# Conditioned transformer block: masked attention, adapter feed-forward and grid stencil

A Trainium2 kernel in raw Bass, and a series of changes to it. Each change is traced through the code, then its result is given.

The kernel runs setup, attention, feed-forward and stencil phases, each with its own instruction queue per engine, and the engines meet only through semaphores. In attention every queue loops over the B batches and walks 64 units per batch, one head and one 128-row query tile each, over a ring of eight `probs` tiles that the sync queue fills with bias. Projections pass as numbered jobs through two `ps_m` banks, handed over by `job_filled` and `job_taken`. Each query and key projection is split into hi and lo parts, which sync-queue copies stack along the rows of `q_stack` and `k_stack`, so that one matmul sums the partial products. The gpsimd queue adds the mask, forms the residual and modulates the next batch, while the vector and scalar queues do normalisation, softmax and the emptying of PSUM.

## The inputs

The reference program's inputs, by name, type and shape:

~~~text
x: float32 [8, 512, 512]
condB_theta: float32 [8]
condB_phi: float32 [8]
itok_B_34_63: int32 [8]
fside_Bx16xSxS_0: float32 [8, 16, 512, 512]
itok_B_0_15: int32 [8]
condB_dt: float32 [8]
mask_Bx1xSxS_bk0: bool [8, 1, 512, 512]
L1_cond_W_ada: float32 [512, 1024]
L1_cond_b_ada: float32 [1024]
L1_cond_Wq: float32 [512, 512]
L1_cond_bq: float32 [512]
L1_cond_Wk: float32 [512, 512]
L1_cond_bk: float32 [512]
L1_cond_Wv: float32 [512, 512]
L1_cond_bv: float32 [512]
L1_cond_Wo: float32 [512, 512]
L1_cond_bo: float32 [512]
L1_cond_W1: float32 [512, 2048]
L1_cond_b1: float32 [2048]
L1_cond_W2: float32 [2048, 512]
L1_cond_b2: float32 [512]
L1_cond_g2: float32 [512]
L1_cond_beta2: float32 [512]
L2_cond_down_W: float32 [128, 512]
L2_cond_down_b: float32 [128]
L2_cond_up_W: float32 [512, 128]
L2_cond_up_b: float32 [512]
L2_cond_expert_W: float32 [16, 128, 128]
L2_cond_expert_b: float32 [16, 128]
L2_cond_domain_emb: float32 [16, 128]
L2_cond_ln_gamma: float32 [512]
L2_cond_ln_beta: float32 [512]
L3_cond_A_grid: float32 [2, 512, 512]
L3_cond_B_grid: float32 [3, 512, 512]
~~~

## The kernel

This version passes the check below. Parts that the changes do not touch are left out, as marked.

~~~python
import math
from contextlib import ExitStack
import concourse.bass as bass
import concourse.mybir as mybir
from concourse.alu_op_type import AluOpType as ALU
ACT = mybir.ActivationFunctionType
F32 = mybir.dt.float32
F32R = mybir.dt.float32r
BF16 = mybir.dt.bfloat16
I32 = mybir.dt.int32
U8 = mybir.dt.uint8
P = 128
S = 512
D = 512
T = S // P
DT = D // P
HEADS = 16
DH = D // HEADS
GH = P // DH
GROUPS = HEADS // GH
STEPS = GROUPS * T
UNITS = STEPS * GH
FF = 2048
FT = FF // P
ADP = 128
EXPERTS = 16
MASKED = -1.0e30
EPS = 1e-5
HALF = D // 2
COND = 2 * D + 4
START = 1
TWO_PI_A = 6.28125
TWO_PI_B = 0.00193500518798828125
TWO_PI_C = 2 * math.pi - TWO_PI_A - TWO_PI_B
ROUND = 1.5 * 2.0 ** 23
PI_IN = 3.1415925
def apart(engine, passed):
    engine.sem_inc(passed, 1)
def identity(nc, pool, ident, zeroed):
# ... lines 40 to 43 left out
def setup(nc, a, cond_dram, bias_dram):
    B = a["x"].shape[0]
    with ExitStack() as ctx:
        def sb(name, shape, dt=F32):
            return ctx.enter_context(nc.sbuf_tensor("su_" + name, shape, dt))
        def sem(name):
            return ctx.enter_context(nc.semaphore("su_" + name))
# ... lines 51 to 66 left out
        ps_t = ctx.enter_context(nc.psum_tensor("su_ps_t", [P, 512], F32))
        ps_c = ctx.enter_context(nc.psum_tensor("su_ps_c", [P, 2, 512], F32))
        ps_b = ctx.enter_context(nc.psum_tensor("su_ps_b", [P, 512], F32))
# ... lines 70 to 73 left out
        SMALL = 7
        with nc.Block() as block:
            @block.sync
            def _(sp):
                sp.dma_start(step_i[:, :], a["itok_B_34_63"].rearrange("(b o) -> b o", o=1)).then_inc(small_in, 16)
                sp.dma_start(freqs[:, :], a["freqs"].partition_broadcast(B)).then_inc(small_in, 16)
                for c in range(2):
                    sp.dma_start(angle[:, c, HALF:HALF + 1], a["condB_theta"].rearrange("(b o) -> b o", o=1)).then_inc(small_in, 16)
                    sp.dma_start(angle[:, c, HALF + 1:HALF + 2], a["condB_phi"].rearrange("(b o) -> b o", o=1)).then_inc(small_in, 16)
                sp.dma_start(b_ada[:, :], a["L1_cond_b_ada"].partition_broadcast(B)).then_inc(small_in, 16)
                sp.dma_start(w_ada[:, :, :], a["L1_cond_W_ada"].rearrange("(t p) n -> p t n", p=P)).then_inc(wada_in, 16)
                sp.dma_start(wo[:, :, :], a["L1_cond_Wo"].rearrange("(t p) n -> p t n", p=P)).then_inc(wo_in, 16)
                sp.dma_start(bv[:, :], a["L1_cond_bv"].rearrange("(t p) -> p t", p=P), allow_slow_non_contiguous=True).then_inc(wo_in, 16)
                sp.dma_start(bo[:, :], a["L1_cond_bo"].partition_broadcast(P)).then_inc(wo_in, 16)
                sp.wait_ge(rows_done, 2)
                sp.dma_start(cond_dram, cond[:, :]).then_inc(stored, 16)
                sp.dma_start(bias_dram, bias[:, :]).then_inc(stored, 16)
                sp.wait_ge(stored, 32)
            @block.gpsimd
            def _(pool):
                identity(nc, pool, ident, zeroed).then_inc(ident_made, 1)
            @block.vector
            def _(dve):
                done = [0]
                def then(ins):
                    ins.then_inc(chain, 1)
                    done[0] += 1
                    dve.wait_ge(chain, done[0])
                v = nc.vector
                dve.wait_ge(small_in, 16 * SMALL)
                then(v.tensor_copy(step_x[:, 0:1], step_i[:, :]))
                then(v.tensor_scalar(step_x[:, 1:2], step_x[:, 0:1], 40.0, None, ALU.mult))
                for c in range(2):
                    then(v.tensor_scalar(angle[:, c, 0:HALF], freqs[:, :], step_x[:, 1:2], None, ALU.mult))
                for c in range(2):
                    then(v.tensor_scalar(turns[:, c, :], angle[:, c, :], 1 / (2 * math.pi), 0.25 * c, ALU.mult, ALU.add))
                then(v.tensor_scalar(turns[:, :, :], turns[:, :, :], ROUND, None, ALU.add))
                then(v.tensor_scalar(turns[:, :, :], turns[:, :, :], ROUND, None, ALU.subtract))
                for part in (TWO_PI_A, TWO_PI_B, TWO_PI_C):
                    then(v.scalar_tensor_tensor(angle[:, :, :], turns[:, :, :], -part, angle[:, :, :], ALU.mult, ALU.add))
                then(v.tensor_scalar(angle[:, 1, :], angle[:, 1, :], math.pi / 2, None, ALU.add))
                then(v.tensor_scalar(angle[:, :, :], angle[:, :, :], PI_IN, -PI_IN, ALU.min, ALU.max))
                dve.wait_ge(turned, 1)
                v.tensor_copy(silu_t[:, :, :].rearrange("p t b -> p (t b)"), ps_t[:, 0:DT * B]).then_inc(turned_out, 1)
                dve.wait_ge(cond_mm, 1)
                v.tensor_tensor(cond[:, 0:2 * D].rearrange("b (c n) -> b c n", c=2), ps_c[0:B, :, :],
                                b_ada[:, :].rearrange("b (c n) -> b c n", c=2), ALU.add).then_inc(chain, 1)
                dve.wait_ge(chain, done[0] + 1)
                v.tensor_scalar(cond[:, 0:D], cond[:, 0:D], 1.0, None, ALU.add).then_inc(chain, 1)
                v.tensor_copy(cond[:, 2 * D:2 * D + 4].rearrange("b (c n) -> b c n", c=2),
                              waves[:, :, HALF:HALF + 2]).then_inc(rows_done, 1)
                dve.wait_ge(bias_mm, 1)
                v.tensor_tensor(bias[:, :], ps_b[:, :], bo[:, :], ALU.add).then_inc(rows_done, 1)
                done_chain = done[0]
            @block.scalar
            def _(act):
                act.wait_ge(chain, 13)
                nc.scalar.activation(waves[:, :, :], angle[:, :, :], ACT.Sin).then_inc(waved, 1)
                act.wait_ge(waved, 1)
                nc.scalar.activation(silu[:, :].rearrange("b (c n) -> b c n", c=2), waves[:, :, 0:HALF],
                                     ACT.Silu).then_inc(waved, 1)
            @block.tensor
            def _(pe):
                pe.wait_ge(ident_made, 1)
                pe.wait_ge(waved, 2)
                for t in range(DT):
                    last = nc.tensor.transpose(ps_t[:, t * B:(t + 1) * B], silu[:, t * P:(t + 1) * P], ident[0:B, 0:B])
                last.then_inc(turned, 1)
                pe.wait_ge(turned_out, 1)
                pe.wait_ge(wada_in, 16)
                for c in range(2):
                    for t in range(DT):
                        last = nc.tensor.matmul(ps_c[0:B, c, :], silu_t[:, t, :], w_ada[:, t, c * D:(c + 1) * D],
                                                start=(t == 0), stop=(t == DT - 1))
                last.then_inc(cond_mm, 1)
                pe.wait_ge(wo_in, 48)
                for t in range(DT):
                    last = nc.tensor.matmul(ps_b[:, :], bv[:, t:t + 1].to_broadcast([P, P]), wo[:, t, :],
                                            start=(t == 0), stop=(t == DT - 1))
                last.then_inc(bias_mm, 1)
def attention(nc, a, cond_dram, bias_dram, x1_dram):
    B = a["x"].shape[0]
    with ExitStack() as ctx:
        def sb(name, shape, dt=F32):
            return ctx.enter_context(nc.sbuf_tensor("at_" + name, shape, dt))
        def sem(name):
            return ctx.enter_context(nc.semaphore("at_" + name))
        def bank(name):
            return ctx.enter_context(nc.psum_tensor("at_" + name, [P, 512], F32))
        ident = sb("ident", [P, P])
        split = [[sb(f"{n}_{part}", [P, DT, D], F32R) for part in ("hi", "lo")] for n in ("wq", "wk", "wv")]
        wq, wk, wv = split
        wo = sb("wo", [P, DT, D])
        bq_raw, bq, bk = sb("bq_raw", [P, GROUPS]), sb("bq", [P, GROUPS]), sb("bk", [P, GROUPS])
        bo = sb("bo", [P, D])
        power, eps = sb("power", [P, T]), sb("eps", [P, T])
        x_in = sb("x_in", [P, T, D])
        cond = sb("cond", [P, COND])
        rot_a, rot_b = sb("rot_a", [P, D]), sb("rot_b", [P, D])
        stats = sb("stats", [P, T, 6])
        moments = sb("moments", [P, T, 2])
        rstd = sb("rstd", [P, T])
        xn = x_in
        residual = sb("residual", [P, T, D])
        mask_in = sb("mask_in", [P, T, S], U8)
        masked_add = sb("masked_add", [P, T, S], BF16)
        xt = [sb(f"xt_{part}", [P, DT, S], F32R) for part in ("hi", "lo")]
        v_sb = sb("v_sb", [P, T, D])
        q_parts = [sb(f"q_{part}", [P, S], F32R) for part in ("hi", "lo")]
        k_parts = [sb(f"k_{part}", [P, S], F32R) for part in ("hi", "lo")]
        KR = 3 * DH
        q_stack = [sb(f"q_stack{i}", [KR, GH, S], F32R) for i in range(2)]
        k_stack = [sb(f"k_stack{i}", [KR, GH, S], F32R) for i in range(2)]
        RING = 8
        passed = ctx.enter_context(nc.semaphore("at_passed"))
        probs = [sb(f"probs{i}", [P, S]) for i in range(RING)]
        probs_t = [sb(f"probs_t{i}", [P, GH, T, P]) for i in range(2)]
        neg_max = [sb(f"neg_max{i}", [P, GH]) for i in range(2)]
        sums = [sb(f"sums{i}", [P, GH]) for i in range(2)]
        spoilt = [sb(f"spoilt{i}", [P, GH]) for i in range(2)]
        recip = [sb(f"recip{i}", [P, GH]) for i in range(2)]
        recip_b = [sb(f"recip_b{i}", [P, P]) for i in range(2)]
        ctx_t = sb("ctx_t", [P, GROUPS, S])
        ps_s = [bank(f"ps_s{i}") for i in range(2)]
        ps_p = [bank(f"ps_p{i}") for i in range(2)]
        ps_x = [bank(f"ps_x{i}") for i in range(2)]
        ps_m = [bank(f"ps_m{i}") for i in range(2)]
        weights_in, zeroed, ident_made, consts = sem("weights_in"), sem("zeroed"), sem("ident_made"), sem("consts")
        x_landed, cond_landed, mask_landed = sem("x_landed"), sem("cond_landed"), sem("mask_landed")
        bias_landed = [sem(f"bias_landed{i}") for i in range(RING)]
        mask_made, bias_masked = sem("mask_made"), sem("bias_masked")
        norm_chain, rstd_made, xn_ready, residual_made = sem("norm_chain"), sem("rstd_made"), sem("xn_ready"), sem("residual_made")
        mod_chain = sem("mod_chain")
        rounded, weights_split = sem("rounded"), sem("weights_split")
        stacked = [sem(f"stacked{i}") for i in range(2)]
        job_filled = [sem(f"job_filled{i}") for i in range(2)]
        job_taken = [sem(f"job_taken{i}") for i in range(2)]
        scores_ready, scores_biased, probs_ready = sem("scores_ready"), sem("scores_biased"), sem("probs_ready")
        probs_turned = sem("probs_turned")
        turned_taken = [sem(f"turned_taken{i}") for i in range(2)]
        recip_made, recip_ready, recip_spread, recip_copied = sem("recip_made"), sem("recip_ready"), sem("recip_spread"), sem("recip_copied")
        spoil_chain = sem("spoil_chain")
        ctx_ready, ctx_taken, x1_made, x1_stored = sem("ctx_ready"), sem("ctx_taken"), sem("x1_made"), sem("x1_stored")
        JOBS = 4 + T + 2 * GROUPS + T
        NJ = JOBS // 2
        JOB_X, JOB_QK, JOB_V, JOB_O = 0, DT, DT + 2, DT + T + 2 * GROUPS
        PARTS = DT + 2 * GROUPS
        STACKS = 16 * 3 * GH
        MOD = 2 * T
        NORM = 8 + 3 * T
        bias_dram_tiles = a["fside_Bx16xSxS_0"].rearrange("b h (p t) k -> b h t p k", t=T)
        def job_q(g):
            return JOB_QK if g == 0 else JOB_V + T + 2 * (g - 1)
        def slot_q(g):
            return (g - 1) * T * GH + 4
        def slot_o(j):
            return (STEPS - T + j + 3) * GH
        with nc.Block() as block:
            @block.sync
            def _(sp):
                for counted in [*job_taken, *turned_taken, *stacked, x1_stored, mod_chain, norm_chain]:
                    sp.sem_inc(counted, START)
                def next_inputs(n):
                    sp.dma_start(x_in[:, :, :], a["x"][n].rearrange("(p t) d -> p t d", t=T)).then_inc(x_landed, 16)
                    sp.dma_start(cond[:, :], cond_dram[n].partition_broadcast(P)).then_inc(cond_landed, 16)
                    sp.dma_start(mask_in[:, :, :], a["mask_Bx1xSxS_bk0"][n, 0].rearrange("(p t) k -> p t k", t=T)).then_inc(mask_landed, 16)
                def stack(b, g, h, which):
                    job = job_q(g) + which
                    parts, out, order = ((q_parts, q_stack, (0, 0, 1)), (k_parts, k_stack, (0, 1, 0)))[which]
                    if h == 0:
                        sp.wait_ge(job_taken[job % 2], START + NJ * b + job // 2 + 1)
                        apart(sp, passed)
                    for row, part in enumerate(order):
                        sp.dma_start(out[g % 2][row * DH:(row + 1) * DH, h, :].bitcast(F32),
                                     parts[part][h * DH:(h + 1) * DH, :].bitcast(F32)).then_inc(stacked[which], 16)
                next_inputs(0)
                for w, n in ((residual, "Wq"), (ctx_t, "Wk"), (v_sb, "Wv"), (wo, "Wo")):
                    sp.dma_start(w[:, :, :], a["L1_cond_" + n].rearrange("(t p) n -> p t n", p=P)).then_inc(weights_in, 16)
                sp.dma_start(bq_raw[:, :], a["L1_cond_bq"].rearrange("(t p) -> p t", p=P), allow_slow_non_contiguous=True).then_inc(weights_in, 16)
                sp.dma_start(bk[:, :], a["L1_cond_bk"].rearrange("(t p) -> p t", p=P), allow_slow_non_contiguous=True).then_inc(weights_in, 16)
                sp.dma_start(bo[:, :], bias_dram).then_inc(weights_in, 16)
                with sp.Fori(0, B) as b:
                    following = sp.snap((b + 1) % B)
                    for u in range(UNITS):
                        s, h = u // GH, u % GH
                        for g in range(GROUPS):
                            for which in range(2):
                                first = slot_q(g) + 7 + 5 * which if g else 4 * which
                                if first <= u < first + GH:
                                    stack(b, g, u - first, which)
                        if u == 16:
                            sp.wait_ge(residual_made, T * b + T)
                            apart(sp, passed)
                            sp.wait_ge(mask_made, b + 1)
                            apart(sp, passed)
                            next_inputs(following)
                        sp.wait_ge(probs_turned, UNITS * b + u + 1)
                        apart(sp, passed)
                        sp.dma_start(probs[u % RING][:, :], bias_dram_tiles[b, (s // T) * GH + h, s % T]).then_inc(bias_landed[u % RING], 16)
                sp.wait_ge(x1_stored, START + 16 * B)
            @block.gpsimd
            def _(pool):
                g_ = nc.gpsimd
                identity(nc, pool, ident, zeroed).then_inc(ident_made, 1)
                g_.memset(power[:, :], -0.5).then_inc(ident_made, 1)
                g_.memset(eps[:, :], EPS).then_inc(ident_made, 1)
                def inverse_deviation(n):
                    pool.wait_ge(norm_chain, START + NORM * n + 8 + 2 * T)
# ... lines 282 to 285 left out
                def modulate(n, t):
                    if t == 0:
                        pool.wait_ge(norm_chain, START + NORM * n + NORM)
                        pool.wait_ge(rstd_made, n + 1)
                    g_.tensor_tensor(xn[:, t, :], xn[:, t, :], cond[:, 0:D], ALU.mult).then_inc(mod_chain, 1)
                    pool.wait_ge(mod_chain, START + MOD * n + 2 + 2 * t)
                    g_.tensor_tensor(xn[:, t, :], xn[:, t, :], cond[:, D:2 * D],
                                     ALU.add).then_inc(xn_ready if t == T - 1 else mod_chain, 1)
                def mask_unit(b, u):
                    if u == 0:
                        pool.wait_ge(mask_made, b + 1)
                    pool.wait_ge(bias_landed[u % RING], 16 * (UNITS // RING) * b + 16 * (u // RING + 1))
                    g_.tensor_tensor(probs[u % RING][:, :], probs[u % RING][:, :], masked_add[:, (u // GH) % T, :],
                                     ALU.add).then_inc(bias_masked, 1)
                def residual_of(b, t):
                    if t == 0:
                        pool.wait_ge(x1_stored, START + 16 * b)
                    g_.tensor_tensor(residual[:, t, :], xn[:, t, :], bo[:, :], ALU.add).then_inc(residual_made, 1)
                pool.wait_ge(ident_made, 3)
                inverse_deviation(0)
                for t in range(T):
                    modulate(0, t)
                pool.wait_ge(weights_in, 16 * 7)
                pool.wait_ge(weights_split, 6)
                with pool.Fori(0, B) as b:
                    for u in range(UNITS):
                        mask_unit(b, u)
                        if 6 <= u < 6 + T:
                            residual_of(b, u - 6)
                        if u == 42:
                            inverse_deviation(b + 1)
                        if u >= 53 and (u - 53) % 3 == 0 and (u - 53) // 3 < T:
                            modulate(b + 1, (u - 53) // 3)
            def norm_steps(dve, v, n):
# ... lines 320 to 323 left out
                def ready():
                    dve.wait_ge(norm_chain, START + NORM * n + k[0])
# ... lines 326 to 328 left out
                for c in range(2):
                    first, second = x4[:, :, 2 * c], x4[:, :, 2 * c + 1]
                    ready()
                    if c == 0:
                        dve.wait_ge(x_landed, 16 * n + 16)
                        dve.wait_ge(cond_landed, 16 * n + 16)
                    link(v.tensor_scalar(rot_a[:, :], second, sin[:, c:c + 1], None, ALU.mult))
                    yield
                    link(v.tensor_scalar(rot_b[:, :], first, sin[:, c:c + 1], None, ALU.mult))
                    yield
                    ready()
                    link(v.scalar_tensor_tensor(y4[:, :, 2 * c], first, cos[:, c:c + 1], rot_a[:, :], ALU.mult, ALU.add))
                    yield
                    link(v.scalar_tensor_tensor(y4[:, :, 2 * c + 1], second, cos[:, c:c + 1], rot_b[:, :], ALU.mult, ALU.subtract))
                    yield
                ready()
                for t in range(T):
                    link(v.bn_stats(stats[:, t, :], xn[:, t, :]))
                    yield
                ready()
                apart(dve, passed)
                for t in range(T):
                    link(v.bn_aggr(moments[:, t, :], stats[:, t, :]))
                for _ in range(8):
                    yield
                dve.wait_ge(rstd_made, n + 1)
                ready()
                for t in range(T):
                    link(v.tensor_scalar(xn[:, t, :], xn[:, t, :], moments[:, t, 0:1], rstd[:, t:t + 1],
                                         ALU.subtract, ALU.mult))
                    yield
            @block.vector
            def _(dve):
                v = nc.vector
                dve.sem_inc(ctx_taken, 2)
                for _ in norm_steps(dve, v, 0):
                    pass
                dve.wait_ge(weights_in, 16 * 7)
                v.tensor_scalar(bq[:, :], bq_raw[:, :], DH ** -0.5, None, ALU.mult).then_inc(consts, 1)
                v.tensor_scalar(residual[:, :, :], residual[:, :, :], DH ** -0.5, None, ALU.mult).then_inc(consts, 1)
                dve.wait_ge(consts, 2)
                for k, (raw, (hi, lo)) in enumerate(zip((residual, ctx_t, v_sb), split)):
                    v.tensor_copy(hi[:, :, :], raw[:, :, :]).then_inc(weights_split, 1)
                    dve.wait_ge(weights_split, 2 * k + 1)
                    v.tensor_tensor(lo[:, :, :], raw[:, :, :], hi[:, :, :].bitcast(F32), ALU.subtract).then_inc(weights_split, 1)
                dve.wait_ge(weights_split, 6)
                def take_job(b, job, out, add=None):
                    i = job % 2
                    dve.wait_ge(job_filled[i], NJ * b + job // 2 + 1)
                    if add is not None:
                        v.tensor_tensor(out, ps_m[i][:, :], add, ALU.add).then_inc(job_taken[i], 1)
                    else:
                        v.tensor_copy(out, ps_m[i][:, :]).then_inc(job_taken[i], 1)
                def take_rest(b, job, part, hi, lo, bias=None):
                    dve.wait_ge(rounded, PARTS * b + part + 1)
                    i = job % 2
                    if bias is None:
                        v.tensor_tensor(lo, ps_m[i][:, :], hi.bitcast(F32), ALU.subtract).then_inc(job_taken[i], 1)
                    else:
                        v.scalar_tensor_tensor(lo, ps_m[i][:, :], bias, hi.bitcast(F32), ALU.add,
                                               ALU.subtract).then_inc(job_taken[i], 1)
                def rest_q(b, g):
                    take_rest(b, job_q(g), DT + 2 * g, q_parts[0][:, :], q_parts[1][:, :], bq[:, g:g + 1])
                def rest_k(b, g):
                    take_rest(b, job_q(g) + 1, DT + 2 * g + 1, k_parts[0][:, :], k_parts[1][:, :], bk[:, g:g + 1])
                def bias_and_max(b, u):
                    s, h = u // GH, u % GH
                    dve.wait_ge(scores_ready, UNITS * b + u + 1)
                    dve.wait_ge(bias_masked, UNITS * b + u + 1)
                    apart(dve, passed)
                    tile = probs[u % RING][:, :].rearrange("p (k t) -> p t k", t=T)
                    v.tensor_tensor_reduce(tile, ps_s[u % 2][:, :].rearrange("p (t k) -> p t k", t=T), tile,
                                           -1.0, 3.0e38, ALU.add, ALU.min,
                                           neg_max[s % 2][:, h:h + 1]).then_inc(scores_biased, 1)
                def take_turned(b, u):
                    s, h = u // GH, u % GH
                    dve.wait_ge(probs_turned, UNITS * b + u + 1 + RING)
                    if h == 1:
                        dve.wait_ge(ctx_ready, STEPS * b + s + 1)
# ... lines 408 to 425 left out
                def make_mask(n):
                    dve.wait_ge(mask_landed, 16 * n + 16)
                    v.tensor_scalar(masked_add[:, :, :], mask_in[:, :, :], MASKED, None, ALU.mult).then_inc(mask_made, 1)
                make_mask(0)
                with dve.Fori(0, B) as b:
# ... lines 431 to 437 left out
                    for t in range(UNITS + 9):
# ... lines 439 to 444 left out
                        for g in range(1, GROUPS):
                            if t == slot_q(g) + 1:
                                rest_q(b, g)
                            if t == slot_q(g) + 1 + GH:
                                rest_k(b, g)
                        if t >= 8 and (t - 8) % GH == GH - 1:
                            take_ctx(b, (t - 8) // GH)
                        if t == 24:
                            norm = norm_steps(dve, v, b + 1)
                        if norm:
                            next(norm, None)
                        if t == UNITS - 2:
                            dve.wait_ge(bias_masked, UNITS * b + UNITS)
                            make_mask(b + 1)
                        for j in range(T):
                            if t == slot_o(j):
                                dve.wait_ge(residual_made, T * b + T)
                                take_job(b, JOB_O + j, residual[:, j, :], add=residual[:, j, :])
            @block.scalar
            def _(act):
                def take_job(b, job, out):
                    i = job % 2
                    act.wait_ge(job_filled[i], NJ * b + job // 2 + 1)
                    nc.scalar.copy(out, ps_m[i][:, :]).then_inc(job_taken[i], 1)
                def round_job(b, job, out, bias=0.0):
                    i = job % 2
                    act.wait_ge(job_filled[i], NJ * b + job // 2 + 1)
                    nc.scalar.activation(out, ps_m[i][:, :], ACT.Identity, bias=bias).then_inc(rounded, 1)
                def round_q(b, g):
                    act.wait_ge(stacked[0], START + STACKS * (GROUPS * b + g))
                    round_job(b, job_q(g), q_parts[0][:, :], bq[:, g:g + 1])
                def round_k(b, g):
                    act.wait_ge(stacked[1], START + STACKS * (GROUPS * b + g))
                    round_job(b, job_q(g) + 1, k_parts[0][:, :], bk[:, g:g + 1])
                def exponent(b, u):
                    s, h = u // GH, u % GH
                    act.wait_ge(scores_biased, UNITS * b + u + 1)
                    tile = probs[u % RING][:, :]
                    nc.scalar.activation(tile, tile, ACT.Exp, scale=-1.0, bias=neg_max[s % 2][:, h:h + 1],
                                         accum_out=sums[s % 2][:, h:h + 1]).then_inc(probs_ready, 1)
                def take_turned(b, u):
                    s, h = u // GH, u % GH
                    act.wait_ge(probs_turned, UNITS * b + u + 1 + RING)
                    if h == 0:
                        act.wait_ge(ctx_ready, STEPS * b + s + 1)
# ... lines 490 to 496 left out
                with act.Fori(0, B) as b:
# ... lines 498 to 503 left out
                    for t in range(UNITS + 8):
# ... lines 505 to 508 left out
                        for g in range(1, GROUPS):
                            if t == slot_q(g) + 1:
                                round_q(b, g)
                            if t == slot_q(g) + 1 + GH:
                                round_k(b, g)
                        if t >= 8 and (t - 8) % GH == GH - 1:
                            copy_recip(b, (t - 8) // GH)
                    for i in range(2):
                        act.wait_ge(job_taken[i], START + NJ * b + NJ)
                    act.dma_start(x1_dram[b].rearrange("(p t) d -> p t d", t=T), residual[:, :, :]).then_inc(x1_stored, 16)
            @block.tensor
            def _(pe):
                def job(b, n, products):
                    i = n % 2
                    pe.wait_ge(job_taken[i], START + NJ * b + n // 2)
                    for k, (lhs, rhs) in enumerate(products):
                        last = nc.tensor.matmul(ps_m[i][:, :], lhs, rhs, start=(k == 0), stop=(k == len(products) - 1))
                    last.then_inc(job_filled[i], 1)
                def parts(left, l_at, right, r_at):
                    return [(left[i][l_at], right[j][r_at]) for i, j in ((0, 0), (0, 1), (1, 0))]
                def project(b, w, n, g):
                    cols = slice(g * P, (g + 1) * P)
                    job(b, n, [pair for t in range(DT)
                               for pair in parts(w, (slice(None), t, cols), xt, (slice(None), t, slice(None)))])
                def scores(b, u):
                    s, h = u // GH, u % GH
                    g, t = s // T, s % T
                    if s % T == 0 and h == 0:
                        for i in range(2):
                            pe.wait_ge(stacked[i], START + STACKS * (GROUPS * b + g + 1))
                    if u >= 2:
                        pe.wait_ge(scores_biased, UNITS * b + u - 1)
                    nc.tensor.matmul(ps_s[u % 2][:, :], q_stack[g % 2][:, h, t * P:(t + 1) * P], k_stack[g % 2][:, h, :],
                                     start=True, stop=True).then_inc(scores_ready, 1)
                def turn(b, u):
# ... lines 544 to 546 left out
                    for t in range(T):
                        last = nc.tensor.transpose(ps_p[u % 2][:, t * P:(t + 1) * P],
                                                   probs[u % RING][:, t:S:T], ident[:, :])
                    last.then_inc(probs_turned, 1)
                def context(b, s):
# ... lines 552 to 555 left out
                    for t in range(T):
                        for h in range(GH):
                            col = g * P + h * DH
                            last = nc.tensor.matmul(ps_x[s % 2][h * DH:(h + 1) * DH, 0:P], v_sb[:, t, col:col + DH],
                                                    probs_t[s % 2][:, h, t, :], start=(t == 0), stop=(t == T - 1))
# ... lines 561 to 568 left out
                pe.wait_ge(weights_split, 6)
                pe.wait_ge(ident_made, 3)
                pe.sem_inc(probs_turned, RING)
                pe.sem_inc(ctx_ready, 2)
                with pe.Fori(0, B) as b:
                    pe.wait_ge(xn_ready, b + 1)
                    for t in range(DT):
                        i = t % 2
                        pe.wait_ge(job_taken[i], START + NJ * b + t // 2)
                        for j in range(T):
                            last = nc.tensor.transpose(ps_m[i][:, j * P:(j + 1) * P], xn[:, j, t * P:(t + 1) * P], ident[:, :])
                        last.then_inc(job_filled[i], 1)
                    for i in range(2):
                        pe.wait_ge(job_taken[i], START + NJ * b + 2)
                    project(b, wq, job_q(0), 0)
                    project(b, wk, job_q(0) + 1, 0)
# ... lines 585 to 604 left out
def feed_forward(nc, a, x1_dram, y_dram):
    B = a["x"].shape[0]
    with ExitStack() as ctx:
        def sb(name, shape, dt=F32):
            return ctx.enter_context(nc.sbuf_tensor("ff_" + name, shape, dt))
        def sem(name):
            return ctx.enter_context(nc.semaphore("ff_" + name))
        def bank(name):
            return ctx.enter_context(nc.psum_tensor("ff_" + name, [P, 512], F32))
# ... lines 614 to 653 left out
        JOB_DOWN = JOB_X + DT
        JOB_MIX, JOB_UP = JOB_DOWN + 1, JOB_DOWN + 2
        JOBS = JOB_UP + T
        JOBS += -JOBS % 4
        NJ = JOBS // 4
        EMPTY = range(JOB_UP + T, JOBS)
        NORM = 3 * T
        Y_NORM = 3 * T
        WEIGHTS = 16
        with nc.Block() as block:
            @block.sync
            def _(sp):
                for counted in [*taken, y_stored, x2_base]:
                    sp.sem_inc(counted, START)
                def load(out, array, **how):
                    sp.dma_start(out, array, **how).then_inc(weights_in, 16)
                sp.dma_start(x1[:, :, :], x1_dram[0].rearrange("(p t) d -> p t d", t=T)).then_inc(x1_landed, 16)
                load(down[:, :], a["L2_cond_down_W"])
                load(up[:, :, :], a["L2_cond_up_W"].rearrange("(t p) n -> p t n", p=P))
                load(experts[:, :, :], a["L2_cond_expert_W"].rearrange("e o i -> o e i"))
                load(dom_i[:, :], a["itok_B_0_15"].partition_broadcast(P))
                load(ids[:, :], a["expert_ids"].partition_broadcast(P))
                load(id_col[:, :], a["expert_ids"].rearrange("(e o) -> e o", o=1))
                load(expert_b[:, :], a["L2_cond_expert_b"])
                load(expert_e[:, :], a["L2_cond_domain_emb"])
                load(w1[:, :, :], a["L1_cond_W1"].rearrange("(t p) n -> p t n", p=P))
                load(w2[:, :, :], a["L1_cond_W2"].rearrange("(t p) n -> p t n", p=P))
                for out, n in ((b1, "L1_cond_b1"), (g2, "L1_cond_g2"), (beta2, "L1_cond_beta2"), (down_b, "L2_cond_down_b")):
                    load(out[:, :], a[n].rearrange("(t p) -> p t", p=P), allow_slow_non_contiguous=True)
                for out, n in ((b2, "L1_cond_b2"), (up_b, "L2_cond_up_b")):
                    load(out[:, :], a[n].partition_broadcast(P))
                sp.dma_start(gamma[:, :], a["L2_cond_ln_gamma"].partition_broadcast(P)).then_inc(consts, 16)
                sp.dma_start(beta[:, :], a["L2_cond_ln_beta"].partition_broadcast(P)).then_inc(consts, 16)
                with sp.Fori(0, B) as b:
                    following = sp.snap((b + 1) % B)
                    sp.wait_ge(x1_base, b + 1)
                    apart(sp, passed)
                    sp.dma_start(x1[:, :, :], x1_dram[following].rearrange("(p t) d -> p t d", t=T)).then_inc(x1_landed, 16)
                    sp.wait_ge(y_ready, b + 1)
                    apart(sp, passed)
                    sp.dma_start(y_dram[b].rearrange("(p t) d -> p t d", t=T), y[:, :, :]).then_inc(y_stored, 16)
                sp.wait_ge(y_stored, START + 16 * B)
                sp.wait_ge(x1_landed, 16 * B + 16)
            @block.gpsimd
            def _(pool):
                g_ = nc.gpsimd
                identity(nc, pool, ident, zeroed).then_inc(ident_made, 1)
                g_.memset(eps[:, :], EPS).then_inc(ident_made, 1)
                pool.wait_ge(ident_made, 2)
                g_.memset(power[:, :], -0.5).then_inc(eps_chain, 1)
                def inverse_deviation(n, out, source, ready, chain_before, made):
# ... lines 705 to 709 left out
                def base_of_x2(b):
                    pool.wait_ge(norm_chain, NORM * b + NORM)
                    pool.wait_ge(x2_base, START + b)
                    pool.wait_ge(taken[(JOB_UP + T - 1) % 4], START + NJ * b)
                    g_.tensor_tensor(x2[:, :, :], x1[:, :, :], b2[:, :].unsqueeze(1).to_broadcast([P, T, D]),
                                     ALU.add).then_inc(x1_base, 1)
                pool.wait_ge(weights_in, 16 * WEIGHTS)
                inverse_deviation(1, rstd, moments, norm_chain, 2 * T, rstd_made)
                with pool.Fori(0, B) as b:
                    base_of_x2(b)
                    inverse_deviation(2 * b + 2, rstd, moments, norm_chain, NORM * b + NORM + 2 * T, rstd_made)
                    pool.wait_ge(filled[(JOB_X + DT - 1) % 4], NJ * b + (JOB_X + DT - 1) // 4 + 1)
                    g_.tensor_tensor(x2[:, :, :], x2[:, :, :], up_b[:, :].unsqueeze(1).to_broadcast([P, T, D]),
                                     ALU.add).then_inc(x2_base, 1)
# ... lines 724 to 743 left out
            def _(dve):
# ... lines 745 to 750 left out
                dve.wait_ge(weights_in, 16 * WEIGHTS)
                dve.wait_ge(ident_made, 1)
                then(v.tensor_copy(dom_in[:, :], dom_i[:, :]))
                then(v.tensor_scalar(dom[:, :], dom_in[:, :], 0.0, float(EXPERTS - 1), ALU.max, ALU.min))
# ... lines 755 to 774 left out
                with dve.Fori(0, B) as b:
                    def take(job):
                        dve.wait_ge(filled[job % 4], NJ * b + job // 4 + 1)
                        return ps[job % 4][:, :]
                    for t in range(1, DT, 2):
                        v.tensor_scalar(ht[:, t, :], take(JOB_H + t), g2[:, t:t + 1], beta2[:, t:t + 1],
                                        ALU.mult, ALU.add).then_inc(taken[(JOB_H + t) % 4], 1)
                    E = (EXPERTS + 3) * b
# ... lines 783 to 794 left out
                    for i in range(4):
                        dve.wait_ge(filled[i], NJ * b + 1)
                    normalise(dve, v, hidden, x1, moments, rstd, norm_chain)
                    dve.wait_ge(x1_base, b + 1)
# ... lines 799 to 807 left out
                    for t in range(T):
                        dve.wait_ge(taken[(JOB_UP + t) % 4], START + NJ * b + (JOB_UP + t) // 4 + 1)
                    statistics(dve, v, y, stats_y, moments_y, y_chain, Y_NORM * b)
                    dve.wait_ge(rstd_y_made, b + 1)
                    normalise(dve, v, y, y, moments_y, rstd_y, y_chain)
                    for job in EMPTY:
                        dve.wait_ge(filled[job % 4], NJ * b + job // 4 + 1)
                        dve.sem_inc(taken[job % 4], 1)
            @block.scalar
            def _(act):
                act.wait_ge(weights_in, 16 * WEIGHTS)
                with act.Fori(0, B) as b:
                    def take(job):
                        act.wait_ge(filled[job % 4], NJ * b + job // 4 + 1)
                        return ps[job % 4][:, :]
                    for t in range(0, DT, 2):
                        nc.scalar.activation(ht[:, t, :], take(JOB_H + t), ACT.Identity, scale=g2[:, t:t + 1],
                                             bias=beta2[:, t:t + 1]).then_inc(taken[(JOB_H + t) % 4], 1)
                    for t in range(FT):
                        nc.scalar.activation(act_t[:, t, :], take(JOB_1 + t), ACT.Gelu_apprx_sigmoid,
                                             bias=b1[:, t:t + 1]).then_inc(taken[(JOB_1 + t) % 4], 1)
                    for t in range(0, DT, 2):
                        nc.scalar.copy(x2t[:, t, :], take(JOB_X + t)).then_inc(taken[(JOB_X + t) % 4], 1)
                    nc.scalar.activation(low[:, :], take(JOB_DOWN), ACT.Gelu,
                                         bias=down_b[:, 0:1]).then_inc(taken[JOB_DOWN % 4], 1)
            @block.tensor
            def _(pe):
                pe.wait_ge(weights_in, 16 * WEIGHTS)
                pe.wait_ge(ident_made, 1)
                for k in range(6):
                    if k >= 4:
# ... lines 839 to 849 left out
                with pe.Fori(0, B) as b:
                    def free(job):
                        pe.wait_ge(taken[job % 4], START + NJ * b + job // 4)
                    def until_taken(job, n):
                        for k in range(max(job, job + n - 4), job + n):
                            pe.wait_ge(taken[k % 4], START + NJ * b + k // 4 + 1)
                    def product(job, pairs):
                        free(job)
# ... lines 858 to 888 left out
def stencil(nc, a, y_dram, edge_dram, ghost_dram, out_dram):
    B = a["x"].shape[0]
    W = D + 2
    with ExitStack() as ctx:
        def sb(name, shape, dt=F32):
            return ctx.enter_context(nc.sbuf_tensor("st_" + name, shape, dt))
        def sem(name):
            return ctx.enter_context(nc.semaphore("st_" + name))
# ... lines 897 to 921 left out
        LINKS = 24
# ... lines 923 to 959 left out
            def _(pool):
                g_ = nc.gpsimd
                pool.wait_ge(grids_made, 1)
                with pool.Fori(0, B) as b:
                    pool.wait_ge(f_landed, 16 * b + 16)
                    pool.wait_ge(batch_done, START + b)
                    g_.tensor_tensor(cols[:, :, 0, 1:D + 1], grid_rt[:, :, :], f[:, :, :], ALU.mult).then_inc(cols_made, 1)
                    g_.tensor_tensor(cols[:, :, 1, 1:D + 1], grid_lf[:, :, :], f[:, :, :], ALU.mult).then_inc(cols_made, 1)
                    g_.tensor_tensor(side[:, :, :], grid_mid[:, :, :], f[:, :, :], ALU.mult).then_inc(cols_made, 1)
                    pool.wait_ge(cols_made, 3 * b + 3)
                    pool.wait_ge(edge_cols, 2 * b + 2)
                    g_.tensor_tensor(side[:, :, :], cols[:, :, 0, 2:W], side[:, :, :], ALU.subtract).then_inc(pool_chain, 1)
                    pool.wait_ge(pool_chain, b + 1)
                    g_.tensor_tensor(side[:, :, :], cols[:, :, 1, 0:D], side[:, :, :], ALU.add).then_inc(side_made, 1)
# ... lines 974 to 996 left out
                    def ready():
                        dve.wait_ge(dve_chain, START + LINKS * b + k[0])
# ... lines 999 to 1047 left out
_INS = ['x', 'condB_theta', 'condB_phi', 'itok_B_34_63', 'fside_Bx16xSxS_0', 'itok_B_0_15', 'condB_dt',
# ... lines 1049 to 1061 left out
def program(nc, a, out_dram):
    B = a["x"].shape[0]
    def scratch(name, shape):
        return nc.dram_tensor(name, shape, F32, kind="Internal").ap()
# ... lines 1066 to 1072 left out
def kernel(**inputs):
# ... lines 1074 to 1079 left out
    for name, array in {**given, **constants()}.items():
        arrays[f"in_{name}"] = array
        args[name] = nc.dram_tensor(f"in_{name}", array.shape, mybir.dt.from_np(array.dtype), kind="ExternalInput").ap()
    out = nc.dram_tensor("out_0", given["x"].shape, F32, kind="ExternalOutput").ap()
# ... lines 1084 to 1086 left out
~~~

## The check

Each version is built for the chip and then run in the instruction-level simulator with its race detector on. The run must end, and the outputs must be finite and agree with the reference within bounds. A version can fail by a data race (a PSUM bank conflict among them), a semaphore race, a deadlock, NaN or inf, wrong values, a read of memory that it has not written, or a refusal by the build. The simulator fills memory that was never written with NaN and refuses most reads of bytes that still belong to an earlier tile.

## Change 1, to the kernel above

~~~diff
--- before.py
+++ after.py
@@ -181,9 +181,8 @@
         v_sb = sb("v_sb", [P, T, D])
         q_parts = [sb(f"q_{part}", [P, S], F32R) for part in ("hi", "lo")]
         k_parts = [sb(f"k_{part}", [P, S], F32R) for part in ("hi", "lo")]
-        KR = 3 * DH
-        q_stack = [sb(f"q_stack{i}", [KR, GH, S], F32R) for i in range(2)]
-        k_stack = [sb(f"k_stack{i}", [KR, GH, S], F32R) for i in range(2)]
+        q_stack = [sb(f"q_stack{i}", [P, GH, S], F32R) for i in range(2)]
+        k_stack = [sb(f"k_stack{i}", [P, GH, S], F32R) for i in range(2)]
         RING = 8
         passed = ctx.enter_context(nc.semaphore("at_passed"))
         probs = [sb(f"probs{i}", [P, S]) for i in range(RING)]
~~~

The change enlarges every q_stack and k_stack tile from KR to P partitions and removes KR, leaving stack and STACKS alone. Two things are to be checked: whether every row of q_stack and k_stack that the matmul in scores reads has been written beforehand, and whether the stacked increments per group still equal STACKS.

The printed writer of both tiles is `stack`. For each head it enumerates a three-element order and copies into `out[g % 2][row * DH:(row + 1) * DH, h, :]` for rows 0, 1 and 2 with DH = 32, which fills partitions 0 to 95. The reader is the matmul in `scores`, whose operands `q_stack[g % 2][:, h, t * P:(t + 1) * P]` and `k_stack[g % 2][:, h, :]` take every partition of the tile. That is now 128, and no printed line writes partitions 96 to 127.

The counts agree: four heads of three copies at 16 each add 192 per tile, and `STACKS = 16 * 3 * GH` is 192. PE therefore passes both `stacked` waits at 193 for group 0, and `scores(0, 0)` then reads `q_stack[0]` with 32 partitions that were never written. `k_stack[0]` has the same fault in the same matmul; the stationary operand `q_stack[0]` has to be in the array first. On a chip the contraction would add 32 stray products to every score.

Verdict: it reads memory that it has not written, or goes out of bounds.

Result: the version read memory that it had not written, or went out of bounds.

~~~text
RuntimeError: Attempt to read data for sbuf tensor at_q_stack0 (id: 53) accessed memory that's partially uninitialized
~~~

## Change 2, to the kernel above

~~~diff
--- before.py
+++ after.py
@@ -301,7 +301,6 @@
                     if t == 0:
                         pool.wait_ge(x1_stored, START + 16 * b)
                     g_.tensor_tensor(residual[:, t, :], xn[:, t, :], bo[:, :], ALU.add).then_inc(residual_made, 1)
-                pool.wait_ge(ident_made, 3)
                 inverse_deviation(0)
                 for t in range(T):
                     modulate(0, t)
~~~

The change removes the gpsimd queue's own wait for ident_made to reach 3 ahead of inverse_deviation(0). Two things are to be checked: whether the memsets of power and eps are ordered before inverse_deviation(0) reads those tiles, and whether each other reader of ident still has a wait of its own that covers the writes of identity.

`ident_made` rises three times on the gpsimd queue: after `identity`, after the memset of `power`, and after `g_.memset(eps[:, :], EPS)`. `inverse_deviation(0)` opens with `pool.wait_ge(norm_chain, START + NORM * n + 8 + 2 * T)`, which is 17 for n = 0. That count comes from the START increment and the vector queue's links in `norm_steps`, whose printed waits are on `norm_chain`, `x_landed`, `cond_landed` and `rstd_made`. The wait on `rstd_made` comes after the links that make up the 17, and none of the others follows the memsets, so nothing orders the write of `eps` before its read.

Issue order does not replace the wait. The Trainium skill's "GPSIMD Engine Reference" says that completion gates only what waits on the instruction's semaphore and does not hold back the next Pool instruction. It reports stale reads only across cores, and here each core reads its own partitions, so the rule broken is the race detector's. The sum with `eps` precedes the exponent.

The other reader, PE, keeps `pe.wait_ge(ident_made, 3)`, which covers `identity` before any transpose. The unordered read of `eps` decides.

Verdict: it fails with a data race.

Result: the version failed with a data race.

~~~text
RaceCondition: Single-core race (core 0)
READ(at_eps) without proper synchronization with prior op WRITE(at_eps) which is Pool instruction #11, but this READ is only synchronized with Pool instructions through #8.
Prior Instruction I-918 :  PL Memset out=[dt.float32@at_eps_set:[[4, 128], [1, 4]]] mode=Const constant=925353388  update:S[at_ident_made]++1
Current Instruction I-921 :  PL TensorTensor wait:S[at_mod_chain]>=1 out=[dt.float32@at_rstd_set:[[4, 128], [1, 4]]] in=[dt.float32@at_moments_set+1:[[8, 128], [2, 4]], dt.float32@at_eps_set:[[4, 128], [1, 4]]] op=AluOpType.add  update:S[at_mod_chain]++1
Prior Instruction Traceback:
  File
~~~

## Change 3, to the kernel above

~~~diff
--- before.py
+++ after.py
@@ -458,7 +458,7 @@
                             make_mask(b + 1)
                         for j in range(T):
                             if t == slot_o(j):
-                                dve.wait_ge(residual_made, T * b + T)
+                                dve.wait_ge(residual_made, b + 1)
                                 take_job(b, JOB_O + j, residual[:, j, :], add=residual[:, j, :])
             @block.scalar
             def _(act):
~~~

The change lowers the vector engine's residual_made threshold before each JOB_O take_job from T * b + T to b + 1. Two things are to be checked: whether residual_of has finished writing residual[:, j, :] before that take_job reads and overwrites it, and whether the bias_masked waits passed by slot_o(j) order all T residual_of writes of batch b first.

`residual_of(b, t)` runs on gpsimd at units 6 to 9 and adds 1 each time, so batch b ends at 4b + 4. The new threshold b + 1 covers one write for b = 0, and for b >= 1 the earlier batches already meet it. Another line carries the order: at `u == 16` the sync queue runs `sp.wait_ge(residual_made, T * b + T)` before `next_inputs(following)`, which gives `x_landed` its increment number b + 2. At `t == 24` the vector queue starts `norm_steps(dve, v, b + 1)` and waits there for `x_landed` at 16(b + 2). It goes on only after all four writes.

`slot_o(j)` is 60, 64, 68 and 72. At `t == UNITS - 2`, which is 62, the vector queue waits for `bias_masked` at 64b + 64, reached by `mask_unit(b, 63)`, issued after `residual_of(b, 3)`. By the Trainium skill's "GPSIMD Engine Reference", each core finishes its share before the next instruction, and completion needs all eight cores. This covers j = 1 to 3 again; j = 0 at slot 60 is covered by the wait at slot 24.

Verdict: it passes the check.

Result: the version passed the check.

## Change 4, to the kernel above

~~~diff
--- before.py
+++ after.py
@@ -181,9 +181,8 @@
         v_sb = sb("v_sb", [P, T, D])
         q_parts = [sb(f"q_{part}", [P, S], F32R) for part in ("hi", "lo")]
         k_parts = [sb(f"k_{part}", [P, S], F32R) for part in ("hi", "lo")]
-        KR = 3 * DH
-        q_stack = [sb(f"q_stack{i}", [KR, GH, S], F32R) for i in range(2)]
-        k_stack = [sb(f"k_stack{i}", [KR, GH, S], F32R) for i in range(2)]
+        q_stack = [sb(f"q_stack{i}", [P, GH, S], F32R) for i in range(2)]
+        k_stack = [sb(f"k_stack{i}", [P, GH, S], F32R) for i in range(2)]
         RING = 8
         passed = ctx.enter_context(nc.semaphore("at_passed"))
         probs = [sb(f"probs{i}", [P, S]) for i in range(RING)]
@@ -218,7 +217,7 @@
         NJ = JOBS // 2
         JOB_X, JOB_QK, JOB_V, JOB_O = 0, DT, DT + 2, DT + T + 2 * GROUPS
         PARTS = DT + 2 * GROUPS
-        STACKS = 16 * 3 * GH
+        STACKS = 16 * 4 * GH
         MOD = 2 * T
         NORM = 8 + 3 * T
         bias_dram_tiles = a["fside_Bx16xSxS_0"].rearrange("b h (p t) k -> b h t p k", t=T)
@@ -237,15 +236,15 @@
                     sp.dma_start(x_in[:, :, :], a["x"][n].rearrange("(p t) d -> p t d", t=T)).then_inc(x_landed, 16)
                     sp.dma_start(cond[:, :], cond_dram[n].partition_broadcast(P)).then_inc(cond_landed, 16)
                     sp.dma_start(mask_in[:, :, :], a["mask_Bx1xSxS_bk0"][n, 0].rearrange("(p t) k -> p t k", t=T)).then_inc(mask_landed, 16)
-                def stack(b, g, h, which):
+                def stack(b, g, which):
                     job = job_q(g) + which
-                    parts, out, order = ((q_parts, q_stack, (0, 0, 1)), (k_parts, k_stack, (0, 1, 0)))[which]
-                    if h == 0:
-                        sp.wait_ge(job_taken[job % 2], START + NJ * b + job // 2 + 1)
-                        apart(sp, passed)
-                    for row, part in enumerate(order):
-                        sp.dma_start(out[g % 2][row * DH:(row + 1) * DH, h, :].bitcast(F32),
-                                     parts[part][h * DH:(h + 1) * DH, :].bitcast(F32)).then_inc(stacked[which], 16)
+                    parts, out = ((q_parts, q_stack), (k_parts, k_stack))[which]
+                    sp.wait_ge(job_taken[job % 2], START + NJ * b + job // 2 + 1)
+                    apart(sp, passed)
+                    for h in range(GH):
+                        for row, part in enumerate(((0, 1, 0, 1), (0, 0, 1, 1))[which]):
+                            sp.dma_start(out[g % 2][row * DH:(row + 1) * DH, h, :].bitcast(F32),
+                                         parts[part][h * DH:(h + 1) * DH, :].bitcast(F32)).then_inc(stacked[which], 16)
                 next_inputs(0)
                 for w, n in ((residual, "Wq"), (ctx_t, "Wk"), (v_sb, "Wv"), (wo, "Wo")):
                     sp.dma_start(w[:, :, :], a["L1_cond_" + n].rearrange("(t p) n -> p t n", p=P)).then_inc(weights_in, 16)
@@ -257,10 +256,10 @@
                     for u in range(UNITS):
                         s, h = u // GH, u % GH
                         for g in range(GROUPS):
-                            for which in range(2):
-                                first = slot_q(g) + 7 + 5 * which if g else 4 * which
-                                if first <= u < first + GH:
-                                    stack(b, g, u - first, which)
+                            if u == (slot_q(g) + 8 if g else RING - 1):
+                                stack(b, g, 0)
+                            if u == (slot_q(g) + 12 if g else RING - 1):
+                                stack(b, g, 1)
                         if u == 16:
                             sp.wait_ge(residual_made, T * b + T)
                             apart(sp, passed)
~~~

The change gives q_stack and k_stack P rows, fills them with four hi/lo copies per head, raises STACKS, and issues each group's copies together at new units. Two things are to be checked: whether the row orders pair each hi and lo part exactly once in scores, and whether the job_taken waits in stack at the new units close no cycle with probs_turned and stacked.

The query rows follow (0, 1, 0, 1) and the key rows (0, 0, 1, 1). Row block by row block, the contraction pairs hi with hi, lo with hi, hi with lo, and lo with lo, each once. Four blocks of DH = 32 fill all 128 partitions that `scores` reads. Each `stack` call issues 16 copies of 16, which is 256, and `STACKS = 16 * 4 * GH` is 256.

`probs_turned` starts at RING = 8, so a copy at unit u has needed turns only through unit u - 9. Group 0 copies at unit 7, needing no turn of batch b, only jobs 4 and 5, which PE projects ahead of its scores. For g >= 1, `slot_q(g)` is 16g - 12: query copies go at 16g - 4, key copies at 16g, needing turns through 16g - 9. Jobs are taken at vector slots 16g - 11 and 16g - 7.

The kernel this edits waits at 16g - 5 and 16g and sends its last key copy at 16g + 3, after turn 16g - 6, yet its PE order satisfies `scores` at 16g. Here every such wait sits no earlier and the last copy sooner, so no cycle closes.

Verdict: it passes the check.

Result: the version passed the check.

## Change 5, on top of change 4

~~~diff
--- before.py
+++ after.py
@@ -217,7 +217,7 @@
         NJ = JOBS // 2
         JOB_X, JOB_QK, JOB_V, JOB_O = 0, DT, DT + 2, DT + T + 2 * GROUPS
         PARTS = DT + 2 * GROUPS
-        STACKS = 16 * 4 * GH
+        STACKS = 16 * 3 * GH
         MOD = 2 * T
         NORM = 8 + 3 * T
         bias_dram_tiles = a["fside_Bx16xSxS_0"].rearrange("b h (p t) k -> b h t p k", t=T)
~~~

The change sets STACKS from 16 * 4 * GH to 16 * 3 * GH, while stack keeps issuing four copies per head. Two things are to be checked: whether the stacked threshold in scores implies that all copies of the group have landed in q_stack and k_stack, and whether the thresholds in round_q and round_k imply that earlier copies have finished reading q_parts and k_parts.

`stack` issues, for each of four heads, four copies that add 16 each, so group 0 moves `stacked[0]` from START = 1 to 257. `scores(0, 0)` waits for `START + STACKS * (GROUPS * b + g + 1)`, now 1 + 192 = 193, which leaves 64 increments outstanding. The Trainium skill's "DMA: Bandwidth & Descriptors" says that a transfer's engines finish independently and that an intermediate count does not tell which bytes have landed. The 193 can come from the first twelve copies, from the last twelve, or from parts of all sixteen. PE then reads `q_stack[0]` with a quarter of its copies unaccounted for, and heads 1 to 3 have no further `stacked` wait. By group 3 the threshold is 769, which groups 0 to 2 alone reach.

`round_q(0, 1)` also waits for 193 on `stacked[0]`, so the scalar engine may overwrite `q_parts[0]` while group 0 copies still read it; `round_k` has the same gap with `k_parts`. This second fault is met later, since `round_q(0, 1)` stands at scalar slot 5 and `scores` uses the threshold at unit 0.

Verdict: it fails with a semaphore race.

Result: the version failed with a semaphore race.

~~~text
SemaphoreRace: PE (I-2783) waits for semaphore $138 at_stacked0 >= 193, which can be met by SP (I-255) (incremented it to 17), SP (I-256) (incremented it to 33), SP (I-257) (incremented it to 49), SP (I-258) (incremented it to 65), SP (I-259) (incremented it to 81), SP (I-260) (incremented it to 97), SP (I-261) (incremented it to 113), SP (I-262) (incremented it to 129), SP (I-263) (incremented it to 145), SP (I-264) (incremented it to 161), SP (I-265) (incremented it to 177), SP (I-266) (incremented it to 193) and also by SP (I-259) (incremented it to 81), SP (I-260) (incremented it to 97), SP (I-261) (incremented it to 113), SP (I-262) (incremented it to 129), SP (I-263) (incremented it to 145), SP (I-264) (incremented it to 161), SP (I-265) (incremented it to 177), SP (I-266) (incremented it to 193), SP (I-267) (incremented it to 209), SP (I-268) (incremented it to 225), SP (I-269) (incremented it to 241), SP (I-270) (incremented it to 257): on hardware the wait may pass after either.
~~~
